# Two transformer layers: attention, routed experts, agent attention, FP4 gated FFN

A Trainium2 kernel in raw Bass, and a series of changes to it. Each change is traced through the code, then its result is given.

The kernel works on 16 tiles of 128 tokens by 128 features, in two halves, four groups of four tiles and, for the last feed-forward, eight units of two tiles. Each engine has its own instruction stream in an `nc.Block()`, and one semaphore per kind of step counts how often that step has completed. The tensor engine writes matmuls and transposes into eight PSUM banks, the scalar engine copies them out and evaluates functions, the vector engine does norms, quantisation steps and residuals, and the GpSimd engine multiplies FP4 codes by their block scales. The last feed-forward is a software pipeline over units: `gate_up`, `silu`, `hidden_mult`, quantisation, `hidden_transposes`, `down` and `result` run on different units at once, with two slots per buffer except `h_t`, which has one. A slot or bank is reused only after a wait that covers, directly or through a later step, the step that last read it.

## The inputs

The reference program's inputs, by name, type and shape:

~~~text
L0_attn_x: float32 [8, 256, 128]
L0_attn_Wq: float32 [128, 128]
L0_attn_Wk: float32 [128, 128]
L0_attn_Wv: float32 [128, 128]
L0_attn_Wo: float32 [128, 128]
L0_ffn_base_W: float32 [128, 128]
L0_ffn_base_b: float32 [128]
L0_ffn_shared_A: float32 [16, 128]
L0_ffn_shared_B: float32 [128, 16]
L0_ffn_routed_A: float32 [6, 16, 128]
L0_ffn_routed_B: float32 [6, 128, 16]
L0_ffn_router_W: float32 [6, 128]
L0_ffn_router_b: float32 [6]
L1_attn_w_qkv: float32 [384, 128]
L1_attn_w_conv1: float32 [128]
L1_ffn_w_gate: float32 [352, 128]
L1_ffn_w_up: float32 [352, 128]
L1_ffn_w_down: float32 [128, 352]
~~~

## The kernel

This version passes the check below. Parts that the changes do not touch are left out, as marked.

~~~python
from contextlib import ExitStack
import concourse.bass as bass
from concourse import mybir
F32 = mybir.dt.float32
I32 = mybir.dt.int32
ALU = mybir.AluOpType
ACT = mybir.ActivationFunctionType
AX_X = mybir.AxisListType.X
P = 128
MM = 512
FP4_BLOCK = 16
FP4_TOP = 6.0
MAGIC = float(2 ** 22)
MAGIC_FLOOR = 1.25 * MAGIC
TIE_DOWN = 1.0 - 2.0 ** -22
RSQRT_BITS = float(0x5F1FFFF9)
RSQRT_K, RSQRT_M = 0.703952253, 2.38924456
LN_EPS = 1e-5
def seq_layers(nc: bass.Bass, x_in, Wq, Wk, Wv, Wo, base_W, base_b, shared_A, shared_B, routed_A, routed_B,
               router_W, router_b, w_qkv, w_conv1, w_gate, w_up, w_down, out):
    B, S, D = x_in.shape
    TB = S // P
    NT = B * TB
    HEADS = 16
    HD = D // HEADS
    E, R, _ = routed_A.shape
    ER = E * R
    INNER = w_gate.shape[0]
    NB_X = D // FP4_BLOCK
    NB_H = INNER // FP4_BLOCK
    CH = [P, P, INNER - 2 * P]
    HALF_B, HALF_T = B // 2, NT // 2
    HALVES = 2
    QT = MM // D
    NQ = NT // QT
    UNITS = B
    assert D == P and TB == 2 and NT == 16 and E * R == 96 and QT == 4
    with ExitStack() as ctx:
        def sb(name, shape, dt=F32):
            return ctx.enter_context(nc.sbuf_tensor(name, shape, dt))
        def sem(name):
            return ctx.enter_context(nc.semaphore(name))
        psum = ctx.enter_context(nc.psum_tensor("psum", [P, 8, MM], F32))
# ... lines 44 to 83 left out
        GX = QT * D
# ... lines 85 to 87 left out
        xqT = sb("xqT", [P, NT, P])
        HN = TB * INNER
        NBU = TB * NB_H
        sil = sb("sil", [P, 2, HN]); h = sb("h", [P, 2, HN])
        h_am = sb("h_am", [P, 2, NBU]); h_s = sb("h_s", [P, 2, NBU]); h_r = sb("h_r", [P, 2, NBU])
        h_n = sb("h_n", [P, 2, HN]); h_R = sb("h_R", [P, 2, HN]); h_t = sb("h_t", [P, HN]); h_q = sb("h_q", [P, 2, HN])
        hqT = sb("hqT", [P, 2, TB, 3, P])
        y4, x4 = x1T, x0
        chain_bank = (bank[4], bank[7])
        LN_STEP = {(2, 3): 1, (3, 0): 2, (3, 1): 3, (3, 2): 4}
        names = ("rs ld_x0 ld_x1 ld_attn ld_gate ld_down ld_ffn ld_rb ld_agent ident_z ident cent mask pads ones "
                 "dve_step act_step "
                 "w1_ps w1_sb w2_ps w2a_sb w2b_ps w2_sb w3_ps w3_sb wgu_n wgu_R wgu_c wgu_q wgu_ps wgu_sb wd_n wd_R wd_c wd_q wd_ps wd_sb "
                 "gram_ps gram_sb x0T_ps x0T_sb gq_ps gq_sb z_ps z_read zd ze attn avT_ps avT_sb mix_ps mix "
                 "y1_ps ss1 rs12 x1 x1_act x1T_ps x1T_sb hr_ps lg lge hw hwT_ps hwT_sb y2_ps ss2 x2 x2_act warm "
                 "agent_ps agent agx_ps agx krow_ps krow_m krow_e kprob kT_ps kT vq_ps vq sc_ps sc srow_ps srow_m srow_e sprob "
                 "sT_ps sT ux_ps ux vb_ps y3 ss3 x3 x3_act "
                 "x_n x_R x_c x_q xqT_ps xqT_sb gu_ps sil h h_n h_R h_c h_q hqT_ps hqT_sb y4_ps y4 ss4 x4 stored").split()
        s = {n: sem("s_" + n) for n in names}
        block = ctx.enter_context(nc.Block())
        def tok(ap):
            return ap.rearrange("b (p j) d -> p b j d", j=TB)
        @block.sync
        def _(sp):
            for k in range(HALVES):
                b0 = k * HALF_B
                sp.dma_start(x0[:, k * HALF_T:(k + 1) * HALF_T, :].rearrange("p (b j) d -> p b j d", j=TB),
                             tok(x_in)[:, b0:b0 + HALF_B]).then_inc(s[f"ld_x{k}"], 16)
                if k == 0:
                    for i, w in enumerate((w_gate, w_up)):
                        sp.dma_start(wgu[:, 3 * i:3 * i + 2, :],
                                     w[0:2 * P, :].rearrange("(c p) d -> p c d", p=P)).then_inc(s["ld_gate"], 16)
                        sp.dma_start(wgu[0:CH[2], 3 * i + 2, :], w[2 * P:INNER, :]).then_inc(s["ld_gate"], 16)
            sp.dma_start(wbase[:, :], base_W).then_inc(s["ld_ffn"], 16)
            sp.dma_start(wsa[:, :], shared_A).then_inc(s["ld_ffn"], 16)
            sp.dma_start(wsb[:, :], shared_B).then_inc(s["ld_ffn"], 16)
            sp.dma_start(wra[0:ER, :], routed_A.rearrange("e r i -> (e r) i")).then_inc(s["ld_ffn"], 16)
            sp.dma_start(wra[ER:ER + E, :], router_W).then_inc(s["ld_ffn"], 16)
            sp.dma_start(wrb[:, 0:ER].rearrange("o (e r) -> o e r", e=E), routed_B.rearrange("e o r -> o e r")).then_inc(s["ld_ffn"], 16)
            sp.dma_start(wrb[:, ER:ER + 1], base_b.rearrange("(o a) -> o a", a=1)).then_inc(s["ld_ffn"], 16)
            sp.dma_start(wqkv[:, :, :], w_qkv.rearrange("(c p) d -> p c d", p=P)).then_inc(s["ld_agent"], 16)
            sp.dma_start(wconv[:, :], w_conv1.rearrange("(p a) -> p a", a=1)).then_inc(s["ld_agent"], 16)
            sp.dma_start(wdn[:, :], w_down).then_inc(s["ld_down"], 16)
            for g in range(NQ):
                sp.wait_ge(s["x4"], g + 1)
                sp.dma_start(tok(out)[:, 2 * g:2 * g + 2],
                             x4[:, g * QT:(g + 1) * QT, :].rearrange("p (b j) d -> p b j d", j=TB)).then_inc(s["stored"], 16)
            sp.wait_ge(s["stored"], 16 * NQ)
        @block.gpsimd
        def _(pool):
            pool.memset(ident[:, :], 0.0).then_inc(s["ident_z"], 1)
            pool.wait_ge(s["ident_z"], 1)
            pool.affine_select(out=ident[:, :], in_=ident[:, :], compare_op=ALU.not_equal, fill=1.0, base=0,
                               pattern=[[-1, P]], channel_multiplier=1).then_inc(s["ident"], 1)
            pool.wait_ge(s["ident"], 1)
            pool.tensor_scalar(cent[:, :], ident[:, :], 1.0, -1.0 / D, ALU.mult, ALU.add).then_inc(s["cent"], 1)
            pool.wait_ge(s["cent"], 1)
            pool.memset(wgu[CH[2]:P, 2:6:3, :], 0.0).then_inc(s["pads"], 1)
            pool.wait_ge(s["pads"], 1)
            pool.memset(head_mask[:, :], 1.0).then_inc(s["mask"], 1)
            pool.wait_ge(s["mask"], 1)
            pool.affine_select(out=head_mask[:, :], in_=head_mask[:, :], compare_op=ALU.is_ge, fill=0.0, base=0,
                               pattern=[[-HD, HEADS], [0, HD]], channel_multiplier=1).then_inc(s["mask"], 1)
            pool.wait_ge(s["mask"], 2)
            pool.affine_select(out=head_mask[:, :], in_=head_mask[:, :], compare_op=ALU.is_ge, fill=0.0, base=HD - 1,
                               pattern=[[HD, HEADS], [0, HD]], channel_multiplier=-1).then_inc(s["mask"], 1)
            pool.dma_start(rbias[:, :], router_b.rearrange("(a e) -> a e", a=1).to_broadcast([P, E])).then_inc(s["ld_rb"], 16)
            pool.wait_ge(s["mask"], 3)
            pool.memset(hwT[ER:ER + 1, :, :], 1.0).then_inc(s["ones"], 1)
            def blocks(ap):
                return ap.rearrange("p (b k) -> p b k", k=FP4_BLOCK)
            def fp4_value(q, scale, dst, done):
                pool.tensor_tensor(blocks(dst), blocks(q), scale.unsqueeze(2).to_broadcast([P, scale.shape[1], FP4_BLOCK]),
                                   ALU.mult).then_inc(s[done], 1)
            pool.wait_ge(s["ones"], 1)
            pool.wait_ge(s["wgu_c"], 1)
            fp4_value(w_n[:, 0:6 * D], w_s[:, 0:nbw], w_q[:, 0:6 * D], "wgu_q")
            pool.wait_ge(s["wd_c"], 1)
            pool.wait_ge(s["wgu_q"], 1)
            fp4_value(w_n[:, 6 * D:], w_s[:, nbw:], w_q[:, 6 * D:], "wd_q")
            before = [("wd_q", 1)]
            def input_value(g):
                n = QT * NB_X
                pool.wait_ge(s["x_c"], g + 1)
                pool.wait_ge(s[before[0][0]], before[0][1])
                fp4_value(x_n[:, g * GX:(g + 1) * GX], x_s[:, g * n:(g + 1) * n], x_q[:, g * GX:(g + 1) * GX], "x_q")
                before[0] = ("x_q", g + 1)
            def hidden_value(u):
                i = u % 2
                pool.wait_ge(s["h_c"], u + 1)
                pool.wait_ge(s[before[0][0]], before[0][1])
                if u >= 2:
                    pool.wait_ge(s["hqT_ps"], TB * (u - 1))
                fp4_value(h_n[:, i, :], h_s[:, i, :], h_q[:, i, :], "h_q")
                before[0] = ("h_q", u + 1)
            input_value(0)
            input_value(1)
            for k in range(UNITS + 1):
                if k:
                    hidden_value(k - 1)
                if k in (2, 4):
                    input_value(k // 2 + 1)
        @block.tensor
        def _(pe):
            def cols(b, n, w=D):
                return b[:, n * w:(n + 1) * w]
            def transposes(b, src, q):
                for i in range(QT):
                    m = pe.transpose(cols(b, i), src[:, q * QT + i, :], ident[:, :])
                return m
            def attn_weights():
                pe.wait_ge(s["ident"], 1)
                pe.wait_ge(s["ld_attn"], 64)
                pe.transpose(cols(bank[7], 0), wq[:, :], ident[:, :])
                pe.transpose(cols(bank[7], 1), wk[:, :], ident[:, :])
                pe.wait_ge(s["cent"], 1)
                pe.matmul(cols(bank[7], 2), wo[:, :], cent[:, :], start=True, stop=True).then_inc(s["w1_ps"], 1)
            def grams(k):
                pe.wait_ge(s[f"ld_x{k}"], 16)
# ... lines 207 to 211 left out
            def x0_transposes(q):
                if q == 0:
                    pe.wait_ge(s["ident"], 1)
                if q >= 2:
                    pe.wait_ge(s["x0T_sb"], q - 1)
# ... lines 217 to 223 left out
            def scores(k):
                pe.wait_ge(s["gq_sb"], k + 1)
                b0 = k * HALF_B
                pe.matmul(bank[6 + k][:, :], wkT[:, :], gq[:, b0:b0 + HALF_B, :].rearrange("p b d -> p (b d)"),
                          start=True, stop=True).then_inc(s["z_ps"], 1)
            def ffn_weights():
                pe.wait_ge(s["ld_ffn"], 16 * 7)
                pe.wait_ge(s["x0T_sb"], 4)
                pe.matmul(bank[2][0:R, 0:D], wsb[:, :], cent[:, :], start=True, stop=True)
                pe.transpose(bank[2][:, D:D + ER + E], wra[:, :], ident[0:ER + E, 0:ER + E])
                pe.matmul(bank[2][0:ER + 1, 2 * D:3 * D], wrb[:, :], cent[:, :], start=True, stop=True).then_inc(s["w2_ps"], 1)
                pe.matmul(bank[3][:, 0:D], ident[:, :], cent[:, :], start=True, stop=False)
                pe.matmul(bank[3][:, 0:D], wbase[:, :], cent[:, :], start=False, stop=False)
            def ffn_weights_end():
                pe.wait_ge(s["w2a_sb"], 1)
                pe.matmul(bank[3][:, 0:D], wsa[:, :], wsbC[:, :], start=False, stop=True).then_inc(s["w2b_ps"], 1)
            def attn_values(k):
                pe.wait_ge(s["attn"], k + 1)
# ... lines 242 to 259 left out
            def x1_transposes(k):
                for q in (2 * k, 2 * k + 1):
                    pe.wait_ge(s["x1_act" if q % 2 else "x1"], q // 2 + 1)
                    if k == 0:
                        pe.wait_ge(s["avT_sb"], 2)
# ... lines 265 to 273 left out
            def hw_transposes(k):
                if k == 0:
                    pe.wait_ge(s["x1T_sb"], 4)
                else:
                    pe.wait_ge(s["hwT_sb"], 2)
                for q in (2 * k, 2 * k + 1):
                    pe.wait_ge(s["hw"], q + 1)
                    for i in range(QT):
                        m = pe.transpose(bank[q % 2][0:ER, i * P:(i + 1) * P], hw[:, q * QT + i, :], ident[:, :])
                    m.then_inc(s["hwT_ps"], 1)
            def ffn_out(k):
                pe.wait_ge(s["ones"], 1)
                pe.wait_ge(s["hw"], 2 * k + 2)
                for q in (2 * k, 2 * k + 1):
                    for i in range(QT):
                        t = q * QT + i
                        y = cols(bank[2 + 4 * k + q % 2], i)
                        pe.matmul(y, x1T[:, t, :], weff[:, :], start=True, stop=False)
                        if i == 0:
                            pe.wait_ge(s["hwT_sb"], q + 1)
                        m = pe.matmul(y, hwT[:, t, :], wrbC[:, :], start=False, stop=True)
                    m.then_inc(s["y2_ps"], 1)
            def agent_weights():
# ... lines 297 to 299 left out
                pe.transpose(bank[5][:, D:2 * D], wqkv[:, 1, :], ident[:, :])
                pe.matmul(bank[5][:, 2 * D:3 * D], wqkv[:, 2, :], cent[:, :], start=True, stop=True).then_inc(s["w3_ps"], 1)
            def gate_up_weights():
                pe.wait_ge(s["wgu_q"], 1)
# ... lines 304 to 308 left out
            def down_weights():
                pe.wait_ge(s["wd_q"], 1)
                pe.wait_ge(s["wgu_sb"], 2)
                for c in range(3):
                    m = pe.matmul(bank[5][0:CH[c], c * D:(c + 1) * D], w_q[:, 6 * D + c * P:6 * D + c * P + CH[c]], cent[:, :],
                                  start=True, stop=True)
                m.then_inc(s["wd_ps"], 1)
            def of(k):
                return range(k * HALF_T, (k + 1) * HALF_T)
            def agent_sums(k):
                pe.wait_ge(s["agent"], k + 1)
                pe.wait_ge(s["x2"], k + 1)
                pe.wait_ge(s["x2_act"], k + 1)
                if k == 0:
                    pe.wait_ge(s["wgu_sb"], 2)
                for t in of(k):
                    b = t // TB % HALF_B
                    m = pe.matmul(chain_bank[k][:, b:b + 1], x2[:, t, :], agent[:, t:t + 1], start=(t % TB == 0), stop=(t % TB == TB - 1))
                m.then_inc(s["agx_ps"], 1)
            def key_row(k):
                pe.wait_ge(s["agx"], k + 1)
                pe.matmul(chain_bank[k][0:HALF_B, 0:D], agx[:, k, :], wk2T[:, :], start=True, stop=True).then_inc(s["krow_ps"], 1)
            def key_column(k):
                pe.wait_ge(s["kprob"], k + 1)
                pe.transpose(chain_bank[k][:, 0:HALF_B], kprob[:, k, :], ident[0:HALF_B, 0:HALF_B]).then_inc(s["kT_ps"], 1)
            def value_query(k):
                pe.wait_ge(s["kT"], k + 1)
                for b in range(HALF_B):
                    m = pe.matmul(cols(chain_bank[k], b), kT[:, k, b:b + 1].to_broadcast([P, P]), wqkv[:, 2, :], start=True, stop=True)
                m.then_inc(s["vq_ps"], 1)
            def score_rows(k):
                pe.wait_ge(s["sc"], k + 1)
                for j in range(TB):
                    m = pe.transpose(chain_bank[k][0:HALF_B, j * P:(j + 1) * P], sc[:, k, j:HALF_T:TB], ident[:, :])
                m.then_inc(s["srow_ps"], 1)
            def score_columns(k):
                pe.wait_ge(s["sprob"], k + 1)
                for j in range(TB):
                    m = pe.transpose(chain_bank[k][:, j * HALF_B:(j + 1) * HALF_B], sprob[:, k, j, :], ident[0:HALF_B, 0:HALF_B])
                m.then_inc(s["sT_ps"], 1)
            def token_sums(k):
                pe.wait_ge(s["sT"], k + 1)
                for t in of(k):
                    b = t // TB % HALF_B
                    m = pe.matmul(chain_bank[k][:, b:b + 1], x2[:, t, :], sT[:, k, t % TB, b:b + 1], start=(t % TB == 0), stop=(t % TB == TB - 1))
                m.then_inc(s["ux_ps"], 1)
            def values(k):
                pe.wait_ge(s["ux"], k + 1)
                for b in range(HALF_B):
                    m = pe.matmul(cols(chain_bank[k], b), ux[:, k, b:b + 1].to_broadcast([P, P]), wv2C[:, :], start=True, stop=True)
                m.then_inc(s["vb_ps"], 1)
            def input_transposes(g):
                pe.wait_ge(s["x_q"], g + 1)
                if g == 0:
                    pe.wait_ge(s["y3"], 2)
                else:
                    pe.wait_ge(s["xqT_sb"], g)
                for i in range(QT):
                    t = g * QT + i
                    m = pe.transpose(cols(bank[4], i), x_q[:, t * D:(t + 1) * D], ident[:, :])
                m.then_inc(s["xqT_ps"], 1)
            def gate_up(u):
                pe.wait_ge(s["xqT_sb"], u * TB // QT + 1)
                for j in range(TB):
                    if u:
                        pe.wait_ge(s["h"], TB * (u - 1) + j + 1)
                    for i in range(2):
                        m = pe.matmul(bank[2 * j + i][:, 0:INNER], xqT[:, u * TB + j, :], wguT[:, i, :], start=True, stop=True)
                    m.then_inc(s["gu_ps"], 1)
            def hidden_transposes(u):
                pe.wait_ge(s["h_q"], u + 1)
                if u:
                    pe.wait_ge(s["hqT_sb"], TB * u)
                for j in range(TB):
                    for c in range(3):
                        o = j * INNER + c * P
                        m = pe.transpose(bank[6 - j][0:CH[c], c * P:(c + 1) * P], h_q[:, u % 2, o:o + CH[c]], ident[:, :])
                    m.then_inc(s["hqT_ps"], 1)
            def down(u):
                if u:
                    pe.wait_ge(s["y4"], u)
                else:
                    pe.wait_ge(s["y3"], 4)
                for j in range(TB):
                    pe.wait_ge(s["hqT_sb"], TB * u + j + 1)
                    for c in range(3):
                        m = pe.matmul(cols(bank[7], j), hqT[0:CH[c], u % 2, j, c, :], wdC[0:CH[c], c, :], start=(c == 0), stop=(c == 2))
                m.then_inc(s["y4_ps"], 1)
            grams(0)
            x0_transposes(0)
# ... lines 399 to 417 left out
            experts_in(0)
            gate_up_weights()
            x1_transposes(1)
            experts_in(1)
            hw_transposes(0)
            ffn_out(0)
            hw_transposes(1)
            ffn_out(1)
            agent_sums(0)
            key_row(0)
            key_column(0)
            value_query(0)
            agent_sums(1)
            score_rows(0)
            key_row(1)
            score_columns(0)
            token_sums(0)
            key_column(1)
            values(0)
            value_query(1)
            down_weights()
            score_rows(1)
            input_transposes(0)
            gate_up(0)
            score_columns(1)
            token_sums(1)
            input_transposes(1)
            values(1)
            pe.wait_ge(s["wd_sb"], 1)
            for k in range(UNITS + 2):
                if k >= 2:
                    hidden_transposes(k - 2)
                if k in (3, 5):
                    input_transposes((k + 1) // 2)
                if k + 1 < UNITS:
                    gate_up(k + 1)
                if k >= 2:
                    down(k - 2)
        @block.scalar
        def _(act):
            for w, d in ((Wq, wq), (Wk, wk), (Wv, wv), (Wo, wo)):
                act.dma_start(d[:, :], w).then_inc(s["ld_attn"], 16)
            def copy(o, i, done):
                act.activation(o, i, ACT.Copy).then_inc(s[done], 1)
            def flat(t, lo, n):
                return t[:, lo:lo + n, :].rearrange("p t d -> p (t d)")
            def gram_copy(k):
                act.wait_ge(s["gram_ps"], k + 1)
                copy(flat(gram, k * HALF_B, HALF_B), bank[k], "gram_sb")
            def x0T_copy(q):
                act.wait_ge(s["x0T_ps"], q + 1)
                copy(flat(x0T, q * QT, QT), bank[2 + q % 2], "x0T_sb")
            def gq_copy(k):
                act.wait_ge(s["gq_ps"], k + 1)
                copy(flat(gq, k * HALF_B, HALF_B), bank[4 + k], "gq_sb")
# ... lines 473 to 477 left out
            def avT_copy(k):
                act.wait_ge(s["avT_ps"], k + 1)
                copy(flat(av_T, k * HALF_B, HALF_B), bank[k], "avT_sb")
            def squares(layer, q, y_of, ready, done, free=None):
                act.wait_ge(s[ready], q + 1)
                if free:
# ... lines 484 to 488 left out
            def first_squares(q):
                squares(0, q, y_tile, "y1_ps", "ss1", (None, None, ("ss1", 1), ("ss1", 2))[q])
            def second_squares(q):
                squares(1, q, y_tile, "y2_ps", "ss2", (("ss1", 3), ("ss1", 4), ("ss2", 1), ("ss2", 2))[q])
            def third_squares(q):
                squares(2, q, lambda t: y3[:, t, :], "y3", "ss3", (("ss2", 3), ("ss2", 4), ("ss3", 1), ("ss3", 2))[q])
            def odd_rows(layer, k):
# ... lines 496 to 499 left out
            def y_tile(t):
                q = t // QT
                return bank[2 + 4 * (q // 2) + q % 2][:, (t % QT) * D:(t % QT + 1) * D]
            def groups(k):
                return (2 * k, 2 * k + 1)
            def x1T_copy(q):
                act.wait_ge(s["x1T_ps"], q + 1)
                copy(flat(x1T, q * QT, QT), bank[q % 2], "x1T_sb")
            def router_exp(k):
                act.wait_ge(s["lg"], k + 1)
                t0 = k * HALF_T
                act.activation(le[:, t0:t0 + HALF_T, :], ld_[:, t0:t0 + HALF_T, :], ACT.Exp).then_inc(s["lge"], 1)
            def hwT_copy(q):
                act.wait_ge(s["hwT_ps"], q + 1)
                copy(hwT[0:ER, q * QT:(q + 1) * QT, :].rearrange("p t d -> p (t d)"), bank[q % 2][0:ER, :], "hwT_sb")
            def small(k, ready, o, i, done):
                act.wait_ge(s[ready], k + 1)
                copy(o, i, done)
            def agx_copy(k):
                small(k, "agx_ps", agx[:, k, :], chain_bank[k][:, 0:HALF_B], "agx")
# ... lines 520 to 523 left out
            def kT_copy(k):
                small(k, "kT_ps", kT[:, k, :], chain_bank[k][:, 0:HALF_B], "kT")
            def score_exp(k):
                act.wait_ge(s["srow_m"], k + 1)
                act.activation(srow[:, k, :], chain_bank[k][0:HALF_B, 0:TB * P], ACT.Exp, bias=smax[:, k:k + 1],
                               accum_out=ssum[:, k:k + 1]).then_inc(s["srow_e"], 1)
            def sT_copy(k):
                small(k, "sT_ps", sT[:, k, :, :].rearrange("p j b -> p (j b)"), chain_bank[k][:, 0:TB * HALF_B], "sT")
            def ux_copy(k):
                small(k, "ux_ps", ux[:, k, :], chain_bank[k][:, 0:HALF_B], "ux")
            def normalise(layer, q):
                y, x, done = {2: (y3, x3, "x3_act"), 3: (y4, x4, "x4")}[layer]
                act.wait_ge(s["rs"], LN_STEP[layer, q])
                for i in range(QT):
                    t = q * QT + i
                    m = act.activation(x[:, t, :], y[:, t, :], ACT.Copy, scale=rs[:, layer, t:t + 1])
                m.then_inc(s[done], 1)
            def input_abs(g):
                act.wait_ge(s["x_n"], g + 1)
                act.activation(x_R[:, g * GX:(g + 1) * GX], x_n[:, g * GX:(g + 1) * GX], ACT.Abs, scale=MAGIC).then_inc(s["x_R"], 1)
            def input_T(g):
                act.wait_ge(s["xqT_ps"], g + 1)
                copy(flat(xqT, g * QT, QT), bank[4], "xqT_sb")
            def silu(u):
                if u >= 2:
                    act.wait_ge(s["h"], TB * (u - 1))
                for j in range(TB):
                    act.wait_ge(s["gu_ps"], TB * u + j + 1)
                    act.activation(sil[:, u % 2, j * INNER:(j + 1) * INNER], bank[2 * j][:, 0:INNER], ACT.Silu).then_inc(s["sil"], 1)
            def h_abs(u):
                act.wait_ge(s["h_n"], u + 1)
                act.activation(h_R[:, u % 2, :], h_n[:, u % 2, :], ACT.Abs, scale=MAGIC).then_inc(s["h_R"], 1)
            def h_T(u):
                if u >= 2:
                    act.wait_ge(s["y4_ps"], u - 1)
                for j in range(TB):
                    act.wait_ge(s["hqT_ps"], TB * u + j + 1)
                    act.activation(hqT[:, u % 2, j, 0:2, :].rearrange("p c d -> p (c d)"), bank[6 - j][:, 0:2 * P], ACT.Copy)
                    copy(hqT[0:CH[2], u % 2, j, 2, :], bank[6 - j][0:CH[2], 2 * P:3 * P], "hqT_sb")
            def y4_squares(u):
                act.wait_ge(s["y4"], u + 1)
                if u >= QT:
                    act.wait_ge(s["ss4"], u - QT + 1)
                elif u == 0:
                    act.wait_ge(s["ss3"], NQ)
                for j in range(TB):
                    t = u * TB + j
                    m = act.activation(junk[:, t % (2 * QT), :], y4[:, t, :], ACT.Square, accum_out=ss[:, 3, t:t + 1])
                m.then_inc(s["ss4"], 1)
            act.wait_ge(s["ident"], 1)
            act.activation(warm[:, :], ident[:, 0:1], ACT.Exp)
            gram_copy(0)
            x0T_copy(0)
            x0T_copy(1)
            act.wait_ge(s["w1_ps"], 1)
            act.activation(wqT[:, :], bank[7][:, 0:D], ACT.Copy)
            act.activation(wkT[:, :], bank[7][:, D:2 * D], ACT.Copy)
            copy(woC[:, :], bank[7][:, 2 * D:3 * D], "w1_sb")
            gram_copy(1)
            gq_copy(0)
# ... lines 584 to 637 left out
            kT_copy(1)
            third_squares(0)
            third_squares(1)
            act.wait_ge(s["wd_ps"], 1)
            act.activation(wdC[:, 0:2, :].rearrange("p c d -> p (c d)"), bank[5][:, 0:2 * D], ACT.Copy)
            copy(wdC[0:CH[2], 2, :], bank[5][0:CH[2], 2 * D:3 * D], "wd_sb")
            input_abs(0)
            input_T(0)
            score_exp(1)
            input_abs(1)
            silu(0)
            sT_copy(1)
            ux_copy(1)
            input_T(1)
            third_squares(2)
            third_squares(3)
            for k in range(UNITS + 3):
                if 2 <= k < UNITS + 2:
                    h_T(k - 2)
                if k in (3, 5):
                    input_T((k + 1) // 2)
                if k == 0:
                    h_abs(k)
                if k + 1 < UNITS:
                    silu(k + 1)
                if 0 < k < UNITS:
                    h_abs(k)
                if k == 1:
                    normalise(2, 3)
                if k >= 3:
                    y4_squares(k - 3)
                if k in (1, 3):
                    input_abs(k // 2 + 2)
                if k == 6:
                    normalise(3, 0)
                if k == 8:
                    normalise(3, 1)
                if k == 9:
                    normalise(3, 2)
        @block.vector
        def _(dve):
            steps = [0]
            def link(ins):
                steps[0] += 1
                ins.then_inc(s["dve_step"], 1)
                dve.wait_ge(s["dve_step"], steps[0])
            def mark(ins):
                steps[0] += 1
                ins.then_inc(s["dve_step"], 1)
                return steps[0]
            def after(step):
                dve.wait_ge(s["dve_step"], step)
            def blocks(ap):
                return ap.rearrange("p (b k) -> p b k", k=FP4_BLOCK)
            def each(ap):
                return ap.unsqueeze(2).to_broadcast([ap.shape[0], ap.shape[1], FP4_BLOCK])
# ... lines 694 to 697 left out
            def fp4_norm(src, inv, dst, done):
                dve.scalar_tensor_tensor(out=blocks(dst), in0=blocks(src), scalar=TIE_DOWN, in1=each(inv),
                                         op0=ALU.mult, op1=ALU.mult).then_inc(s[done], 1)
            def fp4_sum(a, n, t):
                link(dve.scalar_tensor_tensor(out=t, in0=a, scalar=MAGIC_FLOOR, in1=n, op0=ALU.max, op1=ALU.add))
            def fp4_code(a, t, q, done):
                dve.scalar_tensor_tensor(out=q, in0=a, scalar=MAGIC_FLOOR, in1=t, op0=ALU.max, op1=ALU.subtract).then_inc(s[done], 1)
            def fp4_value(q, scale, dst, done):
                dve.tensor_tensor(blocks(dst), blocks(q), each(scale), ALU.mult).then_inc(s[done], 1)
            def rsqrt_step(i, layer, t0, n):
                v, y, a, b = var[:, layer, t0:t0 + n], rs[:, layer, t0:t0 + n], rs_a[:, t0:t0 + n], rs_b[:, t0:t0 + n]
# ... lines 709 to 717 left out
                return dve.scalar_tensor_tensor(out=y, in0=b, scalar=m, in1=y, op0=ALU.add, op1=ALU.mult)
            def rsqrt(layer, t0, n, done=None):
                for i in range(7):
                    link(rsqrt_step(i, layer, t0, n))
                if done:
                    rsqrt_step(7, layer, t0, n).then_inc(s[done], 1)
                else:
                    link(rsqrt_step(7, layer, t0, n))
            def over_features(ap):
                return ap.unsqueeze(2).to_broadcast([P, ap.shape[1], D])
            def tiles(b):
                return b[:, :].rearrange("p (t d) -> p t d", d=D)
            def normalise(layer, q, src, dst, done):
                dve.tensor_tensor(dst[:, q * QT:(q + 1) * QT, :], src, over_features(rs[:, layer, q * QT:(q + 1) * QT]),
                                  ALU.mult).then_inc(s[done], 1)
            def q_bank(q):
                return bank[2 + 4 * (q // 2) + q % 2]
            WN = 6 * D
# ... lines 736 to 741 left out
            def gate_up_sum():
                dve.wait_ge(s["wgu_R"], 1)
                fp4_sum(w_R[:, 0:WN], w_n[:, 0:WN], w_t[:, 0:WN])
            def gate_up_code():
                fp4_code(w_R[:, 0:WN], w_t[:, 0:WN], w_n[:, 0:WN], "wgu_c")
            def down_first():
                dve.wait_ge(s["ld_down"], 16)
                fp4_scale(wdn[:, :], w_am[:, nbw:], w_s[:, nbw:], w_r[:, nbw:])
                fp4_norm(wdn[:, :], w_r[:, nbw:], w_n[:, WN:], "wd_n")
# ... lines 751 to 785 left out
            def dot(a, b, out, sum_):
                return dve.scalar_tensor_tensor(out=out, in0=a, scalar=1.0, in1=b, op0=ALU.mult, op1=ALU.mult, accum_out=sum_)
# ... lines 788 to 794 left out
            def even_rows(layer, k):
                q = 2 * k
                normalise(layer, q, tiles(q_bank(q)), (x1, x2)[layer], ("x1", "x2")[layer])
            def router(k):
                t0 = k * HALF_T
                L = lg[:, t0:t0 + HALF_T, :]
                dve.wait_ge(s["ld_rb"], 16)
                def hr(q, lo, n):
                    return q_bank(q)[:, 0:QT * (ER + E)].rearrange("p (t w) -> p t w", w=ER + E)[:, :, lo:lo + n]
# ... lines 804 to 826 left out
                for q in (2 * k, 2 * k + 1):
                    g = slice(q * QT, (q + 1) * QT)
                    dve.tensor_tensor(hw[:, g, :].rearrange("p t (e r) -> p t e r", r=R),
                                      hr(q, 0, ER).rearrange("p t (e r) -> p t e r", r=R),
                                      gatew[:, g, :].unsqueeze(3).to_broadcast([P, QT, E, R]), ALU.mult).then_inc(s["hw"], 1)
            def agent_dots(k):
                if k == 0:
# ... lines 834 to 845 left out
            def key_max(k):
                dve.wait_ge(s["krow_ps"], k + 1)
                link(dve.tensor_reduce(kmax[:, k:k + 1], chain_bank[k][0:HALF_B, 0:D], AX_X, ALU.max))
                dve.tensor_scalar(kmax[:, k:k + 1], kmax[:, k:k + 1], -float(D) ** -0.5, None, ALU.mult).then_inc(s["krow_m"], 1)
            def key_prob(k):
                dve.wait_ge(s["krow_e"], k + 1)
                link(dve.reciprocal(krec[:, k:k + 1], ksum[:, k:k + 1]))
                dve.tensor_scalar(kprob[:, k, :], krow[:, k, :], krec[:, k:k + 1], None, ALU.mult).then_inc(s["kprob"], 1)
            def score_max(k):
                dve.wait_ge(s["srow_ps"], k + 1)
                dve.tensor_reduce(smax[:, k:k + 1], chain_bank[k][0:HALF_B, 0:TB * P], AX_X, ALU.max, negate=True).then_inc(s["srow_m"], 1)
            def score_prob(k):
                dve.wait_ge(s["srow_e"], k + 1)
                link(dve.reciprocal(srec[:, k:k + 1], ssum[:, k:k + 1]))
                dve.tensor_scalar(sprob[:, k, :, :].rearrange("b j p -> b (j p)"), srow[:, k, :], srec[:, k:k + 1], None, ALU.mult).then_inc(s["sprob"], 1)
            def agent_out(k):
                dve.wait_ge(s["vb_ps"], k + 1)
# ... lines 863 to 868 left out
            def xf(t, g):
                return t[:, g * GX:(g + 1) * GX]
            def input_first(g):
                src = x3[:, g * QT:(g + 1) * QT, :].rearrange("p t d -> p (t d)")
                n = QT * NB_X
                dve.wait_ge(s["x3"] if g < 3 else s["x3_act"], g + 1 if g < 3 else 1)
                fp4_scale(src, x_am[:, g * n:(g + 1) * n], x_s[:, g * n:(g + 1) * n], x_r[:, g * n:(g + 1) * n])
                fp4_norm(src, x_r[:, g * n:(g + 1) * n], xf(x_n, g), "x_n")
            def input_second(g):
                n = QT * NB_X
                dve.wait_ge(s["x_R"], g + 1)
                if g:
                    dve.wait_ge(s["x_c"], g)
                fp4_sum(xf(x_R, g), xf(x_n, g), x_t[:, :])
                fp4_code(xf(x_R, g), x_t[:, :], xf(x_n, g), "x_c")
            def hidden_mult(u):
                i = u % 2
                for j in range(TB):
                    tile = slice(j * INNER, (j + 1) * INNER)
                    dve.wait_ge(s["sil"], TB * u + j + 1)
                    dve.tensor_tensor(h[:, i, tile], sil[:, i, tile], bank[2 * j + 1][:, 0:INNER], ALU.mult).then_inc(s["h"], 1)
            def hidden_max(u):
                i = u % 2
                dve.wait_ge(s["h"], TB * (u + 1))
                return mark(dve.tensor_reduce(h_am[:, i, :], blocks(h[:, i, :]), AX_X, ALU.max, apply_absolute_value=True))
            def hidden_scale(u, maxima):
                i = u % 2
                if u >= 2:
                    dve.wait_ge(s["h_q"], u - 1)
                after(maxima)
                return mark(dve.tensor_scalar(h_s[:, i, :], h_am[:, i, :], 1.0 / FP4_TOP, 1e-12, ALU.mult, ALU.max))
            def hidden_inverse(u, scales):
                i = u % 2
                after(scales)
                return mark(dve.reciprocal(h_r[:, i, :], h_s[:, i, :]))
            def hidden_norm(u, inverses):
                i = u % 2
                after(inverses)
                fp4_norm(h[:, i, :], h_r[:, i, :], h_n[:, i, :], "h_n")
            def hidden_sum(u):
                i = u % 2
                dve.wait_ge(s["h_R"], u + 1)
                if u:
                    dve.wait_ge(s["h_c"], u)
                return mark(dve.scalar_tensor_tensor(out=h_t[:, :], in0=h_R[:, i, :], scalar=MAGIC_FLOOR, in1=h_n[:, i, :], op0=ALU.max, op1=ALU.add))
            def hidden_code(u, sums):
                i = u % 2
                after(sums)
                fp4_code(h_R[:, i, :], h_t[:, :], h_n[:, i, :], "h_c")
            def result(u):
                dve.wait_ge(s["y4_ps"], u + 1)
                dve.tensor_tensor(y4[:, u * TB:(u + 1) * TB, :], tiles(bank[7])[:, 0:TB, :], x3[:, u * TB:(u + 1) * TB, :],
                                  ALU.add).then_inc(s["y4"], 1)
            def spread(layer, squares, q0, n, done="rs"):
                dve.wait_ge(s[squares], (q0 + n) * (2 if layer == 3 else 1))
                rsqrt(layer, q0 * QT, n * QT, done)
            chain_at = [0]
            def spread_step(i, layer, t0, n, squares, count):
                if i == 0:
                    dve.wait_ge(s[squares], count)
                else:
                    after(chain_at[0])
                if i < 7:
                    chain_at[0] = mark(rsqrt_step(i, layer, t0, n))
                else:
                    rsqrt_step(i, layer, t0, n).then_inc(s["rs"], 1)
            def norm_input(q):
                spread(2, "ss3", q, 1, None)
                normalise(2, q, y3[:, q * QT:(q + 1) * QT, :], x3, "x3")
# ... lines 938 to 972 left out
            score_max(1)
            norm_input(1)
            score_prob(1)
            input_first(1)
            input_second(1)
            for k in range(UNITS + 3):
                chain = {0: None, 1: (2, 2 * QT, 2 * QT, "ss3", 4), 5: (3, 0, QT, "ss4", 2), 7: (3, QT, QT, "ss4", 4)}.get(k)
                if k < UNITS:
                    hidden_mult(k)
                if chain:
                    spread_step(0, *chain)
                if 1 <= k <= UNITS:
                    sums = hidden_sum(k - 1)
                if chain:
                    spread_step(1, *chain)
                if k < UNITS:
                    maxima = hidden_max(k)
                if chain:
                    spread_step(2, *chain)
                if 1 <= k <= UNITS:
                    hidden_code(k - 1, sums)
                if chain:
                    spread_step(3, *chain)
                if k < UNITS:
                    scales = hidden_scale(k, maxima)
                if chain:
                    spread_step(4, *chain)
                if k < UNITS:
                    inverses = hidden_inverse(k, scales)
                if chain:
                    spread_step(5, *chain)
                if k < UNITS:
                    hidden_norm(k, inverses)
                if k >= 3:
                    result(k - 3)
                if chain:
                    spread_step(6, *chain)
                if k in (2, 4):
                    input_second(k // 2 + 1)
                if chain:
                    spread_step(7, *chain)
                if k == 0:
                    agent_out(1)
                if k == 1:
                    dve.wait_ge(s["rs"], 1)
                    normalise(2, 2, y3[:, 2 * QT:3 * QT, :], x3, "x3")
                if k in (1, 3):
                    input_first(k // 2 + 2)
                if k == 9:
                    spread(3, "ss4", 2, 1)
            spread(3, "ss4", 3, 1, None)
            normalise(3, 3, y4[:, 3 * QT:, :], x4, "x4")
_INS = ['L0_attn_x', 'L0_attn_Wq', 'L0_attn_Wk', 'L0_attn_Wv', 'L0_attn_Wo', 'L0_ffn_base_W', 'L0_ffn_base_b',
        'L0_ffn_shared_A', 'L0_ffn_shared_B', 'L0_ffn_routed_A', 'L0_ffn_routed_B', 'L0_ffn_router_W',
        'L0_ffn_router_b', 'L1_attn_w_qkv', 'L1_attn_w_conv1', 'L1_ffn_w_gate', 'L1_ffn_w_up', 'L1_ffn_w_down']
def kernel(**inputs):
    import numpy as _np
    import concourse.bacc as _bacc
    from concourse import mybir as _mybir
    from concourse.bass_utils import run_bass_kernel_spmd as _run
    nc = _bacc.Bacc("TRN2", target_bir_lowering=False, num_devices=1)
    arrays, args = {}, []
    for name in _INS:
        a = _np.ascontiguousarray(inputs[name])
        arrays[f"in_{name}"] = a
        args.append(nc.dram_tensor(f"in_{name}", a.shape, _mybir.dt.from_np(a.dtype), kind="ExternalInput").ap())
    x = arrays["in_L0_attn_x"]
    args.append(nc.dram_tensor("out_0", x.shape, _mybir.dt.from_np(x.dtype), kind="ExternalOutput").ap())
# ... lines 1041 to 1044 left out
~~~

## The check

Each version is built for the chip and then run in the instruction-level simulator with its race detector on. The run must end, and the outputs must be finite and agree with the reference within bounds. A version can fail by a data race (a PSUM bank conflict among them), a semaphore race, a deadlock, NaN or inf, wrong values, a read of memory that it has not written, or a refusal by the build. The simulator fills memory that was never written with NaN and refuses most reads of bytes that still belong to an earlier tile.

## Change 1, to the kernel above

~~~diff
--- before.py
+++ after.py
@@ -369,12 +369,12 @@
                 m.then_inc(s["xqT_ps"], 1)
             def gate_up(u):
                 pe.wait_ge(s["xqT_sb"], u * TB // QT + 1)
+                if u:
+                    pe.wait_ge(s["h"], u)
                 for j in range(TB):
-                    if u:
-                        pe.wait_ge(s["h"], TB * (u - 1) + j + 1)
                     for i in range(2):
                         m = pe.matmul(bank[2 * j + i][:, 0:INNER], xqT[:, u * TB + j, :], wguT[:, i, :], start=True, stop=True)
-                    m.then_inc(s["gu_ps"], 1)
+                m.then_inc(s["gu_ps"], 1)
             def hidden_transposes(u):
                 pe.wait_ge(s["h_q"], u + 1)
                 if u:
@@ -545,11 +545,11 @@
                 act.wait_ge(s["xqT_ps"], g + 1)
                 copy(flat(xqT, g * QT, QT), bank[4], "xqT_sb")
             def silu(u):
+                act.wait_ge(s["gu_ps"], u + 1)
                 if u >= 2:
-                    act.wait_ge(s["h"], TB * (u - 1))
-                for j in range(TB):
-                    act.wait_ge(s["gu_ps"], TB * u + j + 1)
-                    act.activation(sil[:, u % 2, j * INNER:(j + 1) * INNER], bank[2 * j][:, 0:INNER], ACT.Silu).then_inc(s["sil"], 1)
+                    act.wait_ge(s["h"], u - 1)
+                act.activation(sil[:, u % 2, :].rearrange("p (j n) -> p j n", j=TB), psum[:, 0:2 * TB:2, 0:INNER],
+                               ACT.Silu).then_inc(s["sil"], 1)
             def h_abs(u):
                 act.wait_ge(s["h_n"], u + 1)
                 act.activation(h_R[:, u % 2, :], h_n[:, u % 2, :], ACT.Abs, scale=MAGIC).then_inc(s["h_R"], 1)
@@ -883,13 +883,12 @@
                 fp4_code(xf(x_R, g), x_t[:, :], xf(x_n, g), "x_c")
             def hidden_mult(u):
                 i = u % 2
-                for j in range(TB):
-                    tile = slice(j * INNER, (j + 1) * INNER)
-                    dve.wait_ge(s["sil"], TB * u + j + 1)
-                    dve.tensor_tensor(h[:, i, tile], sil[:, i, tile], bank[2 * j + 1][:, 0:INNER], ALU.mult).then_inc(s["h"], 1)
+                dve.wait_ge(s["sil"], u + 1)
+                dve.tensor_tensor(h[:, i, :].rearrange("p (j n) -> p j n", j=TB), sil[:, i, :].rearrange("p (j n) -> p j n", j=TB),
+                                  psum[:, 1:2 * TB:2, 0:INNER], ALU.mult).then_inc(s["h"], 1)
             def hidden_max(u):
                 i = u % 2
-                dve.wait_ge(s["h"], TB * (u + 1))
+                dve.wait_ge(s["h"], u + 1)
                 return mark(dve.tensor_reduce(h_am[:, i, :], blocks(h[:, i, :]), AX_X, ALU.max, apply_absolute_value=True))
             def hidden_scale(u, maxima):
                 i = u % 2
~~~

The change replaces the two per-tile steps of gate_up, silu and hidden_mult with one step per unit, reading strided PSUM views and counting gu_ps, sil and h once per unit. Two things are to be checked: whether every wait on gu_ps, sil and h names the per-unit count its data needs, and whether gate_up(u) writes banks 0 to 3 only after silu(u-1) and hidden_mult(u-1) have read them.

`gate_up(u)` issues four matmuls per unit, and its single `m.then_inc(s["gu_ps"], 1)` sits on the last one. The TensorE page of the Trainium skill says that matmuls start and end in program order, so gu_ps at u + 1 means that all four outputs are complete. `silu(u)` waits for that count, reads planes 0 and 2 through `psum[:, 0:2 * TB:2, 0:INNER]` and adds one to sil. `hidden_mult(u)` waits for sil at u + 1, reads planes 1 and 3 and adds one to h, and `hidden_max(u)` waits for h at u + 1. Slot u % 2 of sil was last read by `hidden_mult(u - 2)`, which gave h the count u - 1 that `silu(u)` waits for. Every wait names its unit.

`gate_up(u)` waits for h at u, given by `hidden_mult(u - 1)` once it has read banks 1 and 3. That step had waited for sil at u, so `silu(u - 1)` had read banks 0 and 2. All four banks are free before the first matmul. Each need leads to a lower unit or to an earlier step of the same unit, and the old `j = 1` waits already asked for the same steps, so no circle forms.

Verdict: it passes the check.

Result: the version passed the check.

## Change 2, to the kernel above

~~~diff
--- before.py
+++ after.py
@@ -187,6 +187,7 @@
                     hidden_value(k - 1)
                 if k in (2, 4):
                     input_value(k // 2 + 1)
+        W = (1, 10, 1, 3, 1, 10, 8, 2, 1)
         @block.tensor
         def _(pe):
             def cols(b, n, w=D):
@@ -315,6 +316,9 @@
                 m.then_inc(s["wd_ps"], 1)
             def of(k):
                 return range(k * HALF_T, (k + 1) * HALF_T)
+            def keep_warm(n):
+                for _ in range(n):
+                    pe.matmul(bank[0][:, 0:P], ident[:, :], ident[:, :], start=True, stop=True)
             def agent_sums(k):
                 pe.wait_ge(s["agent"], k + 1)
                 pe.wait_ge(s["x2"], k + 1)
@@ -424,20 +428,28 @@
             hw_transposes(1)
             ffn_out(1)
             agent_sums(0)
+            keep_warm(W[0])
             key_row(0)
+            keep_warm(W[1])
             key_column(0)
+            keep_warm(W[2])
             value_query(0)
             agent_sums(1)
             score_rows(0)
             key_row(1)
+            keep_warm(W[3])
             score_columns(0)
+            keep_warm(W[4])
             token_sums(0)
             key_column(1)
             values(0)
             value_query(1)
             down_weights()
+            keep_warm(W[5])
             score_rows(1)
+            keep_warm(W[6])
             input_transposes(0)
+            keep_warm(W[7])
             gate_up(0)
             score_columns(1)
             token_sums(1)
@@ -571,7 +583,7 @@
                     m = act.activation(junk[:, t % (2 * QT), :], y4[:, t, :], ACT.Square, accum_out=ss[:, 3, t:t + 1])
                 m.then_inc(s["ss4"], 1)
             act.wait_ge(s["ident"], 1)
-            act.activation(warm[:, :], ident[:, 0:1], ACT.Exp)
+            act.activation(warm[:, :], ident[:, 0:1], ACT.Exp).then_inc(s["warm"], 1)
             gram_copy(0)
             x0T_copy(0)
             x0T_copy(1)
@@ -644,6 +656,8 @@
             input_abs(0)
             input_T(0)
             score_exp(1)
+            act.wait_ge(s["warm"], 1)
+            act.activation(warm[:, :], ident[:, 0:1], ACT.Silu)
             input_abs(1)
             silu(0)
             sT_copy(1)
~~~

The change inserts keep_warm matmuls of ident into bank[0] along the agent chain, and adds a Silu activation into warm before input_abs(1). Two things are to be checked: whether every read of bank[0]'s earlier contents is complete before the first keep_warm and no needed result lies there until gate_up(0), and whether the second write of warm is ordered after the first by the semaphore warm.

`hw_transposes(1)` writes bank[0] for q = 2, and `hwT_copy` reads it into hwT. `ffn_out(1)` waits on the tensor queue for hwT_sb at 4, so all four copies are done before `keep_warm(W[0])`. The x1 transposes that used bank[0] earlier were copied out before `hw_transposes(0)` passed its wait for x1T_sb at 4. From there to `gate_up(0)`, `ffn_out` writes banks 2, 3, 6 and 7, the chain steps write `chain_bank`, which is banks 4 and 7, `down_weights` writes bank[5] and `input_transposes(0)` writes bank[4]. The 36 inserted matmuls write only `bank[0][:, 0:P]` with `start=True`, and `gate_up(0)` opens bank[0] afresh with `start=True`. They destroy nothing that is needed.

The first write of warm now carries `.then_inc(s["warm"], 1)`, and `act.wait_ge(s["warm"], 1)` stands directly before the Silu write. The increment fires when the Exp activation completes, so the second write cannot overlap the first. The Exp activation comes earlier on the same queue and waits only for ident, so the wait is always met.

Verdict: it passes the check.

Result: the version passed the check.

## Change 3, on top of change 2

~~~diff
--- before.py
+++ after.py
@@ -102,7 +102,7 @@
                  "y1_ps ss1 rs12 x1 x1_act x1T_ps x1T_sb hr_ps lg lge hw hwT_ps hwT_sb y2_ps ss2 x2 x2_act warm "
                  "agent_ps agent agx_ps agx krow_ps krow_m krow_e kprob kT_ps kT vq_ps vq sc_ps sc srow_ps srow_m srow_e sprob "
                  "sT_ps sT ux_ps ux vb_ps y3 ss3 x3 x3_act "
-                 "x_n x_R x_c x_q xqT_ps xqT_sb gu_ps sil h h_n h_R h_c h_q hqT_ps hqT_sb y4_ps y4 ss4 x4 stored").split()
+                 "x_n x_R x_c x_q xqT_ps xqT_sb gu_ps sil h h_n h_R h_c h_q h_q_last hqT_ps hqT_sb y4_ps y4 ss4 x4 x4_last stored").split()
         s = {n: sem("s_" + n) for n in names}
         block = ctx.enter_context(nc.Block())
         def tok(ap):
@@ -129,7 +129,7 @@
             sp.dma_start(wconv[:, :], w_conv1.rearrange("(p a) -> p a", a=1)).then_inc(s["ld_agent"], 16)
             sp.dma_start(wdn[:, :], w_down).then_inc(s["ld_down"], 16)
             for g in range(NQ):
-                sp.wait_ge(s["x4"], g + 1)
+                sp.wait_ge(s["x4" if g < NQ - 1 else "x4_last"], g + 1 if g < NQ - 1 else 1)
                 sp.dma_start(tok(out)[:, 2 * g:2 * g + 2],
                              x4[:, g * QT:(g + 1) * QT, :].rearrange("p (b j) d -> p b j d", j=TB)).then_inc(s["stored"], 16)
             sp.wait_ge(s["stored"], 16 * NQ)
@@ -182,12 +182,12 @@
                 before[0] = ("h_q", u + 1)
             input_value(0)
             input_value(1)
-            for k in range(UNITS + 1):
+            for k in range(UNITS):
                 if k:
                     hidden_value(k - 1)
                 if k in (2, 4):
                     input_value(k // 2 + 1)
-        W = (1, 10, 1, 3, 1, 10, 8, 2, 1)
+        W = (1, 10, 1, 3, 1, 10, 8, 2, 1, 8, 2)
         @block.tensor
         def _(pe):
             def cols(b, n, w=D):
@@ -380,7 +380,10 @@
                         m = pe.matmul(bank[2 * j + i][:, 0:INNER], xqT[:, u * TB + j, :], wguT[:, i, :], start=True, stop=True)
                     m.then_inc(s["gu_ps"], 1)
             def hidden_transposes(u):
-                pe.wait_ge(s["h_q"], u + 1)
+                if u < UNITS - 1:
+                    pe.wait_ge(s["h_q"], u + 1)
+                else:
+                    pe.wait_ge(s["h_q_last"], 1)
                 if u:
                     pe.wait_ge(s["hqT_sb"], TB * u)
                 for j in range(TB):
@@ -663,8 +666,6 @@
             sT_copy(1)
             ux_copy(1)
             input_T(1)
-            third_squares(2)
-            third_squares(3)
             for k in range(UNITS + 3):
                 if 2 <= k < UNITS + 2:
                     h_T(k - 2)
@@ -672,18 +673,21 @@
                     input_T((k + 1) // 2)
                 if k == 0:
                     h_abs(k)
+                    third_squares(2)
                 if k + 1 < UNITS:
                     silu(k + 1)
+                if k == 0:
+                    third_squares(3)
+                if k == 7:
+                    normalise(3, 0)
                 if 0 < k < UNITS:
                     h_abs(k)
                 if k == 1:
                     normalise(2, 3)
-                if k >= 3:
+                if 3 <= k < UNITS + 2:
                     y4_squares(k - 3)
                 if k in (1, 3):
                     input_abs(k // 2 + 2)
-                if k == 6:
-                    normalise(3, 0)
                 if k == 8:
                     normalise(3, 1)
                 if k == 9:
@@ -993,6 +997,8 @@
                 chain = {0: None, 1: (2, 2 * QT, 2 * QT, "ss3", 4), 5: (3, 0, QT, "ss4", 2), 7: (3, QT, QT, "ss4", 4)}.get(k)
                 if k < UNITS:
                     hidden_mult(k)
+                if k >= 3:
+                    result(k - 3)
                 if chain:
                     spread_step(0, *chain)
                 if 1 <= k <= UNITS:
@@ -1005,6 +1011,11 @@
                     spread_step(2, *chain)
                 if 1 <= k <= UNITS:
                     hidden_code(k - 1, sums)
+                if k == UNITS:
+                    i = (UNITS - 1) % 2
+                    dve.wait_ge(s["h_c"], UNITS)
+                    dve.wait_ge(s["hqT_ps"], TB * (UNITS - 2))
+                    fp4_value(h_n[:, i, :], h_s[:, i, :], h_q[:, i, :], "h_q_last")
                 if chain:
                     spread_step(3, *chain)
                 if k < UNITS:
@@ -1017,8 +1028,6 @@
                     spread_step(5, *chain)
                 if k < UNITS:
                     hidden_norm(k, inverses)
-                if k >= 3:
-                    result(k - 3)
                 if chain:
                     spread_step(6, *chain)
                 if k in (2, 4):
@@ -1034,8 +1043,13 @@
                     input_first(k // 2 + 2)
                 if k == 9:
                     spread(3, "ss4", 2, 1)
-            spread(3, "ss4", 3, 1, None)
-            normalise(3, 3, y4[:, 3 * QT:, :], x4, "x4")
+            dve.wait_ge(s["y4"], UNITS)
+            for t in range(NT - TB, NT):
+                m = dot(y4[:, t, :], y4[:, t, :], prod[:, t, :], ss[:, 3, t:t + 1])
+            link(m)
+            dve.wait_ge(s["ss4"], UNITS - 1)
+            rsqrt(3, 3 * QT, QT)
+            normalise(3, 3, y4[:, 3 * QT:, :], x4, "x4_last")
 _INS = ['L0_attn_x', 'L0_attn_Wq', 'L0_attn_Wk', 'L0_attn_Wv', 'L0_attn_Wo', 'L0_ffn_base_W', 'L0_ffn_base_b',
         'L0_ffn_shared_A', 'L0_ffn_shared_B', 'L0_ffn_routed_A', 'L0_ffn_routed_B', 'L0_ffn_router_W',
         'L0_ffn_router_b', 'L1_attn_w_qkv', 'L1_attn_w_conv1', 'L1_ffn_w_gate', 'L1_ffn_w_up', 'L1_ffn_w_down']
~~~

The change moves the last unit's h_q product and sums of squares to the vector engine, with semaphores h_q_last and x4_last, and reorders result, third_squares and normalise. Two things are to be checked: whether the vector write of h_q follows all earlier uses of its slot and precedes hidden_transposes(UNITS - 1), and whether all four ss columns of the last group are complete before rsqrt reads them.

Unit 7 uses slot 1 of h_q, as unit 5 did, and the GpSimd loop now covers units 0 to 6. Before its product the vector engine waits for h_c at 8, given by `hidden_code(7)`, and for hqT_ps at `TB * (UNITS - 2)`, which is 12. `hidden_transposes(5)` gives increments 11 and 12 when it has read slot 1, and it had itself waited for h_q at 6, the write of unit 5. The slot's writer and reader are therefore finished. `hidden_transposes(7)` waits for h_q_last, which this product raises.

The last group is tiles 12 to 15. The guard `3 <= k < UNITS + 2` runs `y4_squares(0)` to `y4_squares(6)`; the seventh ss4 increment covers tiles 12 and 13, and the vector engine waits for 7. After y4 reaches 8, two `dot` calls fill columns 14 and 15. `link(m)` waits for the second, and the VectorE page of the Trainium skill says that an intervening vector op or a semaphore each removes a stale read. All four columns are complete when `rsqrt(3, 3 * QT, QT)` starts. The moved steps keep their waits and need nothing from a later trip: `result(k - 3)` waits for `down(k - 3)` of tensor trip k - 1, `normalise(3, 0)` for the rs step of vector trip 5, and `third_squares(3)` stands behind `silu(1)`, which needs `gate_up(1)` and so `hidden_mult(0)` of vector trip 0.

Verdict: it passes the check.

Result: the version passed the check.

## Change 4, on top of change 3

~~~diff
--- before.py
+++ after.py
@@ -460,8 +460,13 @@
             values(1)
             pe.wait_ge(s["wd_sb"], 1)
             for k in range(UNITS + 2):
+                if k == UNITS:
+                    pe.wait_ge(s["h"], TB * UNITS)
+                    keep_warm(W[9])
                 if k >= 2:
                     hidden_transposes(k - 2)
+                if k >= UNITS:
+                    keep_warm(W[10])
                 if k in (3, 5):
                     input_transposes((k + 1) // 2)
                 if k + 1 < UNITS:
~~~

The change adds a wait on h and keep_warm(W[9]) when the tensor engine's loop reaches UNITS, and keep_warm(W[10]) after hidden_transposes in the last two iterations. Two things are to be checked: whether h reaching TB * UNITS means that every read of bank[0] by silu has ended, and whether h can reach that count without any tensor instruction placed after the wait.

`hidden_mult(7)` gives the last two of the 16 increments of h, each after a wait for sil at 15 or 16. Those two come from `silu(7)`, whose j = 0 step reads bank[0] and whose j = 1 step reads bank[2]. `gate_up(7)`, the last step to fill these banks, stands in trip k = 6 of the tensor loop. Past the wait, the 8 + 2 + 2 inserted matmuls write only `bank[0][:, 0:P]`, while `hidden_transposes` writes banks 6 and 5 and `down` writes bank[7]. Every silu read of bank[0] has ended.

The wait stands in tensor trip 8. `hidden_mult(7)` opens vector trip 7 and needs `silu(7)` from scalar trip 6, which needs gu_ps at 16 from `gate_up(7)` in tensor trip 6. In front of it on the scalar queue, `h_T(4)` needs hqT_ps at 10, also from tensor trip 6. In vector trip 6, `result(3)` needs y4_ps at 4 from `down(3)` in tensor trip 5. Each of these tensor steps precedes the wait, and `keep_warm` waits for nothing, so h reaches 16 and the loop goes on.

Verdict: it passes the check.

Result: the version passed the check.
